# A change to a kernel

A Trainium2 kernel in Tile. Each change is traced through the code before it is run; then its result is given, and at the end why.

## The inputs

From the reference program:

~~~python
kernel_name = 'mk_conv_seq_d4_conv_nchw256_6ddeb5'
~~~

The reference program's inputs, by name, type and shape:

~~~text
x: float32 [16, 256, 28, 28]
L0_conv_weights: float32 [256, 256, 3, 3]
L0_conv_gamma: float32 [256]
L0_conv_beta: float32 [256]
L1_conv_a_move: float32 [256]
L1_conv_a_alpha1: float32 [256]
L1_conv_a_alpha2: float32 [256]
L1_conv_a_w: float32 [256, 256, 3, 3]
L1_conv_a_bn1: float32 [4, 256]
L1_conv_a_bn2: float32 [4, 256]
L1_conv_a_scale: float32 [256]
L1_conv_a_se_w1: float32 [32, 256]
L1_conv_a_se_b1: float32 [32]
L1_conv_a_se_w2: float32 [256, 32]
L1_conv_a_se_b2: float32 [256]
L1_conv_f_move: float32 [256]
L1_conv_f_alpha2: float32 [256]
L1_conv_f_w: float32 [256, 256]
L1_conv_f_bn1: float32 [4, 256]
L1_conv_f_bn2: float32 [4, 256]
L1_conv_f_scale: float32 [256]
L1_conv_f_se_w1: float32 [32, 256]
L1_conv_f_se_b1: float32 [32]
L1_conv_f_se_w2: float32 [256, 32]
L1_conv_f_se_b2: float32 [256]
L2_conv_w1: float32 [256, 256, 3, 3]
L2_conv_w2: float32 [256, 256, 3, 3]
L2_conv_g1: float32 [256]
L2_conv_b1: float32 [256]
L2_conv_g2: float32 [256]
L2_conv_b2: float32 [256]
L2_conv_g3: float32 [256]
L2_conv_b3: float32 [256]
L2_conv_a1: float32 [256]
L2_conv_a2: float32 [256]
L2_conv_a3: float32 [256]
L3_conv_Wq: float32 [64, 256]
L3_conv_Wk: float32 [64, 256]
L3_conv_Wv: float32 [64, 256]
L3_conv_Wp: float32 [256, 64]
~~~

## The kernel

This version passes the check below. Parts that the changes do not touch are left out, as marked.

~~~python
from contextlib import ExitStack
import concourse.bass as bass
import concourse.tile as tile
from concourse import mybir
from concourse.masks import make_identity
from concourse._compat import with_exitstack
F32 = mybir.dt.float32
FR = mybir.dt.float32r
BF16 = mybir.dt.bfloat16
I16 = mybir.dt.int16
I32 = mybir.dt.int32
AF = mybir.ActivationFunctionType
ALU = mybir.AluOpType
AX = mybir.AxisListType
ET = mybir.EngineType
PSUM = bass.MemoryType.PSUM
P = 128
B = 16
S = 28
N = S * S
HN = N // 2
HR = S // 2
K9 = 256 * 9
# ... lines 24 to 29 stand in the diff
VECS = (
    ["g0", "b0", "a_move", "a_alpha1", "a_alpha2"]
    + [f"a_bn1_{i}" for i in range(4)] + [f"a_bn2_{i}" for i in range(4)]
    + ["a_scale", "a_se_b2", "f_move", "f_alpha2"]
    + [f"f_bn1_{i}" for i in range(4)] + [f"f_bn2_{i}" for i in range(4)]
    + ["f_scale", "f_se_b2", "g1", "b1", "g2", "b2", "g3", "b3", "a1", "a2", "a3"]
)
@with_exitstack
def conv_seq_kernel(ctx: ExitStack, tc: tile.TileContext, d: dict, out: bass.AP):
    nc = tc.nc
    V, A, T = nc.vector, nc.scalar, nc.tensor
    const = ctx.enter_context(tc.tile_pool(name="const", bufs=1))
    wpool = ctx.enter_context(tc.tile_pool(name="wpool", bufs=1))
    small = ctx.enter_context(tc.tile_pool(name="small", bufs=3))
    xpool = ctx.enter_context(tc.tile_pool(name="xpool", bufs=1))
    dram = ctx.enter_context(tc.tile_pool(name="dram", bufs=1, space=bass.MemoryType.DRAM))
    vec = const.tile([P, len(VECS), 2], F32, name="vec")
    nc.sync.dma_start(out=vec, in_=d["vecs"])
    def pv(name):
# ... lines 49 to 70 stand in the diff
        V.tensor_tensor(o, a, b, op)
        return o
    def inv_std(name, var):
        v, r, t = vtile(name + "_v"), vtile(name + "_r"), vtile(name + "_t")
        V.tensor_scalar(v, var, EPS, None, ALU.add)
        A.activation(t, v, AF.Sqrt)
        V.reciprocal(r, t)
        tt(t, r, r, ALU.mult)
        tt(t, t, v, ALU.mult)
        V.tensor_scalar(t, t, -0.5, 1.5, ALU.mult, ALU.add)
        return tt(r, r, t, ALU.mult)
    def affine(name, inv, gamma, beta, mean):
        s, c = vtile(name + "_s"), vtile(name + "_c")
        tt(s, gamma, inv, ALU.mult)
        tt(c, mean, s, ALU.mult)
        tt(c, beta, c, ALU.subtract)
        return s, c
    def load_taps(pool, src, k, g, tag="st", bufs=2):
        st = pool.tile([P, 3, 256], F32, tag=tag, name="st", bufs=bufs)
        nc.sync.dma_start(out=st, in_=src[k, :, 3 * g:3 * g + 3, :])
        return st
    def packed_weights(pool, **kw):
# ... lines 93 to 100 stand in the diff
            n = chunks.index((k, g))
# ... lines 102 to 118 stand in the diff
                T.matmul(part[:, mo:mo + 1], lhsT=ab[:, mo * P:(mo + 1) * P], rhs=ones, start=True, stop=True)
            if k == 0 and g == 0:
                V.tensor_scalar(total, part, 1.0 / K9, None, ALU.mult)
            else:
                V.scalar_tensor_tensor(total, part, 1.0 / K9, total, ALU.mult, ALU.add)
        return [[lambda c=c, f=f: f(*c) for c in chunks] for f in (sign, add_up)]
    def both(first, second):
        def run(f, s):
            f()
            s()
        return [lambda f=f, s=s: run(f, s) for f, s in zip(first, second)]
    def split2(dsts, st):
# ... lines 131 to 167 stand in the diff
        m, v = vtile(name + "_m"), vtile(name + "_var")
        for k in range(2):
            mv = small.tile([P, 2], F32, tag="mv", name="mv")
            V.bn_aggr(mv, st[:, k].rearrange("p c s -> p (c s)"))
            V.tensor_copy(m[:, k:k + 1], mv[:, 0:1])
            V.tensor_copy(v[:, k:k + 1], mv[:, 1:2])
        return m, v
    def sign_bn(name, sf, m, v, gamma, beta):
        t = vtile(name + "_sv")
        tt(t, sf, sf, ALU.mult)
        tt(t, t, v, ALU.mult)
        r = inv_std(name, t)
        tt(r, r, sf, ALU.mult)
        return affine(name, r, gamma, beta, m)
    def combine(name, a, f, c=0.0):
# ... lines 183 to 189 stand in the diff
    x2d = [dram.tile([P, 2, N], F32, name=f"x2d_{b}") for b in range(B)]
    x2 = [None] * B
    def room_x2(b, pool=xpool, bufs=3):
        x2[b] = pool.tile([P, 2, N], F32, tag="x2", name=f"x2_{b}", bufs=bufs)
    def load_x2(b, *room):
        room_x2(b, *room)
        nc.sync.dma_start(out=x2[b], in_=x2d[b])
    with tc.tile_pool(name="ps_conv", bufs=3, space=PSUM) as psc, \
            tc.tile_pool(name="ps_sm", bufs=2, space=PSUM) as pss:
# ... lines 199 to 212 stand in the diff
                xs[b] = ph.tile([P, 2, N], F32, tag="xs", name=f"xs{b}", bufs=4)
                nc.sync.dma_start(out=xs[b], in_=d["x"][b])
# ... lines 215 to 234 stand in the diff
                st = ph.tile([P, 3, 256], F32, tag="st", name="st", bufs=2)
                nc.sync.dma_start(out=st, in_=d["w1"][k, :, c::3, :])
                V.tensor_scalar(st, st, -1.0, 1.0, ALU.max, ALU.min)
                a, s, m = (quarter(t)[:, 0:256] for t in ("t1", "up", "vp"))
                tt(a, st[:, 0, :], st[:, 2, :], ALU.add)
                tt(s, a, st[:, 1, :], ALU.add)
                tt(m, a, st[:, 1, :], ALU.subtract)
                for u, (w, f) in enumerate(((st[:, 0, :], 1.0), (s, 0.5), (m, 0.5), (st[:, 2, :], 1.0))):
                    hi, lo = (x[:, k, c, u, :] for x in w1)
                    A.activation(hi, w, AF.Copy, scale=f)
                    V.scalar_tensor_tensor(lo, w, f, hi.bitcast(F32), ALU.mult, ALU.subtract)
            def fw_step():
                st = ph.tile([P, 3, 256], F32, tag="st", name="stf", bufs=2)
# ... lines 248 to 275 stand in the diff
            zb1 = tt(vtile("zb1"), bi0, pv("a_move"), ALU.add)
            ra1, ra2, rf2 = (combine("r" + q, pv(q), -1.0, 1.0) for q in ("a_alpha1", "a_alpha2", "f_alpha2"))
            ns1, ns3, nc3, nbi0 = (combine(q, v, -1.0) for q, v in (("ns1", s1), ("ns3", s3), ("nc3", c3), ("nbi0", bi0)))
            zb2 = tt(vtile("zb2"), c2, pv("f_move"), ALU.add)
            mix_x, mix_y, mix_c, s24 = (const.tile([P, 2, 2], F32, name=n) for n in ("mix_x", "mix_y", "mix_c", "s24"))
            w_1, w_2, b_1 = (ph.tile(sh, F32, name=n) for sh, n in (([P, 2, P], "se1"), ([P, 256], "se2"), ([64, 1], "seb")))
            hidden = [ph.tile([P, 2], F32, name=f"hidden{i}") for i in range(3)]
            for t in (w_1, w_2, *hidden):
                nc.gpsimd.memset(t, 0.0)
            for g, (q, scale, shift, s_) in enumerate((("a", pv("a_scale"), bi0, s2), ("f", pv("f_scale"), c2, s4))):
                V.tensor_scalar(mix_x[:, g], scale, 1.0 / N, None, ALU.mult)
                V.tensor_scalar(mix_y[:, g], scale, -1.0 / N, 1.0 / N, ALU.mult, ALU.add)
                tt(mix_c[:, g], scale, shift, ALU.mult)
                V.tensor_copy(s24[:, g], s_)
                rows = slice(32 * g, 32 * g + 32)
                nc.sync.dma_start(out=w_1[:, :, rows], in_=d[f"se1_{q}"])
                nc.sync.dma_start(out=w_2[rows], in_=d[f"se2_{q}"])
                nc.sync.dma_start(out=b_1[rows], in_=d[f"seb_{q}"])
            def hidden_sums(p):
                ps = pss.tile([P, 2], F32, tag="sm", name="hid")
                for k in range(2):
                    T.matmul(ps, lhsT=w_1[:, k, :], rhs=p[:, :, k], start=(k == 0), stop=(k == 1))
                return [ps[32 * g:32 * g + 32, g:g + 1] for g in range(2)]
# ... lines 299 to 305 stand in the diff
                    sums[t] = [small.tile([P, 2, 2], F32, tag=q, name=f"{q}{t}", bufs=4) for q in ("sx", "sy")]
                    for g in range(2):
                        if not 0 <= t - 1 - g < B:
                            for v in sums[t]:
                                nc.gpsimd.memset(v[:, g], 0.0)
                return sums[t]
            def full(tag, name, bufs):
                return ph.tile([P, N], F32, tag=tag, name=name, bufs=bufs)
            def relu_neg(ap, bias=0.0, scale=-1.0):
                r = full("rn", "rn", 4)
                A.activation(r if len(ap.shape) == 2 else halves(r), ap, AF.Relu, bias=bias, scale=scale)
                return r
            def enter(b):
                sx = sums_of(b + 1)[0][:, 0]
                for k in range(2):
                    x = xs[b][:, k, :]
                    V.scalar_tensor_tensor(
                        x, ns[b][:, k, :], sc0[:, k:k + 1], x, ALU.mult, ALU.add, accum_out=sx[:, k:k + 1]
                    )
                    A.activation(inner(pads[b % 2], k), img(x), AF.Sign, bias=zb1[:, k:k + 1], saturate=False)
            def transform(b):
                rows = pads[b % 2].rearrange("p k (i two) c -> p k two i c", two=2)
                e, o = rows[:, :, 0], rows[:, :, 1]
                e0, e1, o0, o1 = e[:, :, 0:HR], e[:, :, 1:HR + 1], o[:, :, 0:HR], o[:, :, 1:HR + 1]
                terms = (
                    (e0, e1, ALU.subtract), (o0, e1, ALU.add), (e1, o0, ALU.subtract), (o0, o1, ALU.subtract)
                )
                for pair in ((1, 2), (0, 3)):
# ... lines 334 to 340 stand in the diff
                    r = relu_neg(x, nbi0[:, k:k + 1])
                    V.scalar_tensor_tensor(x, r, ra1[:, k:k + 1], x, ALU.mult, ALU.add)
            def conv(b, mo, u, ps):
                n = 0
                for k in range(2):
                    for w in w1:
                        for c in range(3):
# ... lines 348 to 354 stand in the diff
                            n += 1
            ys, us = {}, {}
            pairs = {}
            def conv_pair(b, mo, i, u):
                if i == 0:
                    pairs[b, mo, u > 0 and u < 3] = conv_ps()
                conv(b, mo, u, pairs[b, mo, u > 0 and u < 3][:, i, :HN])
            def sum_pair(b, mo):
                ps = pairs.pop((b, mo, True))
                t1, up, vp = quarter("t1"), quarter("up"), quarter("vp")
                A.activation(t1, ps[:, 0, :HN], AF.Identity, bias=c1[:, mo:mo + 1], scale=s1[:, mo:mo + 1])
                V.scalar_tensor_tensor(up, ps[:, 1, :HN], s1[:, mo:mo + 1], t1, ALU.mult, ALU.add)
                V.scalar_tensor_tensor(vp, ps[:, 1, :HN], ns1[:, mo:mo + 1], t1, ALU.mult, ALU.add)
                pairs[b, mo] = (up, vp)
            def rows_out(b, mo):
                ps = pairs.pop((b, mo, False))
                up, vp = pairs.pop((b, mo))
                y = full("yu", f"y{b}_{mo}", 6)
                ys[b, mo] = y
                two = y.rearrange("p (a two b) -> p two a b", two=2, b=S)
                for i, (t, s) in enumerate(((up, s1), (vp, ns1))):
                    V.scalar_tensor_tensor(
                        two[:, i], ps[:, i, :HN].rearrange("p (a b) -> p a b", b=S), s[:, mo:mo + 1],
                        t.rearrange("p (a b) -> p a b", b=S), ALU.mult, ALU.add,
                    )
                pairs[b, mo] = relu_neg(y)
            def prelu_out(b, mo):
                y = ys[b, mo]
                V.scalar_tensor_tensor(
                    y, pairs.pop((b, mo)), ra2[:, mo:mo + 1], y, ALU.mult, ALU.add,
                    accum_out=sums_of(b + 1)[1][:, 0, mo:mo + 1],
                )
            def gates_hidden(t):
                x, y = sums_of(t)
                p, r = (small.tile([P, 2, 2], F32, tag=f"g{i}", name=f"g{i}") for i in range(2))
                tt(p, x, mix_x, ALU.mult)
                tt(r, y, mix_y, ALU.mult)
                tt(p, p, r, ALU.add)
                h = hidden[t % 3]
                for g, ps in enumerate(hidden_sums(p)):
                    rows = slice(32 * g, 32 * g + 32)
                    A.activation(h[rows, g:g + 1], ps, AF.Relu, bias=b_1[rows])
                return h
            def gates(h):
                ps = pss.tile([P, 2, 2], F32, tag="sm", name="gate")
# ... lines 400 to 402 left out
                for i, b2 in enumerate((pv("a_se_b2"), pv("f_se_b2"))):
                    for k in range(2):
                        A.activation(g[:, i, k:k + 1], ps[:, k, i:i + 1], AF.Sigmoid, bias=b2[:, k:k + 1])
                return tt(g, g, s24, ALU.mult)
            z2 = [None] * B
            def branch1_a(b, g):
                for k in range(2):
                    y = ys[b, k]
                    A.activation(y, y, AF.Identity, bias=ones, scale=g[:, k:k + 1])
            def branch1_b(b):
                sv = sums_of(b + 2)[0][:, 1]
                room_x2(b)
                z2[b] = ph.tile([P, 2, N], FR, tag="z2", name=f"z2_{b}", bufs=1)
                for k in range(2):
                    v = x2[b][:, k, :]
                    V.scalar_tensor_tensor(
                        v, xs[b][:, k, :], bi0[:, k:k + 1], ys.pop((b, k)), ALU.add, ALU.mult,
                        accum_out=sv[:, k:k + 1],
                    )
                    A.activation(z2[b][:, k, :], v, AF.Sign, bias=zb2[:, k:k + 1])
            def conv1x1(b):
                for mo in range(2):
                    ps = conv_ps()
# ... lines 426 to 438 left out
            def unit_a(b):
                for mo in range(2):
                    m, ps = slice(mo, mo + 1), us[b, mo][:, :, :HN]
                    u = full("yu", f"u{b}_{mo}", 6)
                    if b == B - 1 and mo == 1:
                        V.tensor_scalar(halves(u), ps, s3[:, m], c3[:, m], ALU.mult, ALU.add)
                    else:
                        A.activation(halves(u), ps, AF.Identity, bias=c3[:, m], scale=s3[:, m])
                    us[b, mo] = (u, relu_neg(ps, nc3[:, m], ns3[:, m]))
            def unit_b(b):
                su = sums_of(b + 2)[1][:, 1]
                for mo in range(2):
                    u, r = us[b, mo]
                    V.scalar_tensor_tensor(
                        u, r, rf2[:, mo:mo + 1], u, ALU.mult, ALU.add, accum_out=su[:, mo:mo + 1]
                    )
            def branch2(b, g):
                for k in range(2):
                    v = x2[b][:, k, :]
                    V.scalar_tensor_tensor(v, us.pop((b, k))[0], g[:, k:k + 1], v, ALU.mult, ALU.add)
                    for i in range(2):
                        V.bn_stats(stats[:, k, 2 * b + i, :], v[:, i * HN:(i + 1) * HN])
                nc.gpsimd.dma_start(out=x2d[b], in_=x2[b])
            w2a = [packed_weights(wpool, tag="wa"), None]
            steps = both(*sign_weights(ph, w2a, d["w2a"], sf1, pss, spare_dve=True))[:5]
            enter(0)
            transform(0)
            for b in range(B + 2):
                now, one, two, ahead = b < B, 0 <= b - 1 < B, 0 <= b - 2 < B, b + 1 < B
                if now:
                    for i, u in enumerate((1, 2)):
# ... lines 470 to 495 left out
                if b + 2 < B:
                    load_x(b + 2, True)
# ... lines 498 to 504 left out
                if now:
                    sum_pair(b, 1)
                    for i, u in enumerate((0, 3)):
# ... lines 508 to 514 left out
                    prelu_out(b, 1)
                if b >= 2 and steps:
                    steps.pop(0)()
        ppool = ctx.enter_context(tc.tile_pool(name="ppool", bufs=1))
        pt = [ppool.tile([P, 2, N], F32, name=f"p_{b}") for b in range(B)]
# ... lines 520 to 576 stand in the diff
            tt(bg3, bg3, cc, ALU.add)
            A.activation(small.tile([P, 2], F32, tag="mv", name="e"), sg3, AF.Exp, scale=0.0)
    wqk = const.tile([P, 2, P], F32, name="wqk")
    wv = const.tile([P, 2, 64], F32, name="wv")
    wp = const.tile([P, 256], F32, name="wp")
# ... lines 582 to 585 left out
    va = [const.tile([MC, NC_, P], F32, tag=f"pad{i}", name=f"va{i}") for i in range(2)]
    for i in range(2):
        nc.gpsimd.memset(va[i][:, :, 64:P], 1.0)
    worst = const.tile([P, 4 * B], F32, name="worst")
    nc.gpsimd.memset(worst, 0.0)
    xd = [dram.tile([P, 2, N], F32, name=f"xd_{b}") for b in range(B)]
    finish = (sg3, bg3, pt, x2d, x2, load_x2, xd)
    attend_unshifted(tc, d, out, wqk, wv, wp, va, worst, pv, finish)
    w1_, ok, flag = (small.tile([P, 1], t, name=n) for t, n in ((F32, "w1_"), (F32, "ok"), (I32, "flag")))
    V.tensor_reduce(w1_, worst, AX.X, ALU.add)
    V.tensor_scalar(ok, w1_, LIMIT, None, ALU.is_le)
    with tc.tile_pool(name="ps_ok", bufs=1, space=PSUM) as pool:
        count = pool.tile([P, 1], F32, name="count")
        T.matmul(count[0:1, :], lhsT=ok, rhs=ones, start=True, stop=True)
        V.tensor_scalar(flag[0:1, :], count[0:1, :], -1.0, float(P), ALU.mult, ALU.add)
    again = nc.values_load(flag[0:1, 0:1], min_val=0, max_val=P)
    with tc.If(again > 0):
# ... lines 603 to 605 left out
def halves(ap):
    return ap.rearrange("p (h n) -> p h n", h=2)
def project_v(nc, pool, v_, x, wv):
    ps = two_banks(pool, "mi")
# ... lines 610 to 615 left out
    nc.scalar.copy(v_[:, :, 0:64], ps[:MC, 0, :NC_ * 64].rearrange("p (c r) -> p c r", r=64))
@with_exitstack
def attend_unshifted(ctx, tc, d, out, wqk, wv, wp, va, worst, pv, finish):
    nc = tc.nc
    V, A, T = nc.vector, nc.scalar, nc.tensor
    sg3, bg3, x, x2d, x2, load_x2, xd = finish
    ph = ctx.enter_context(tc.tile_pool(name="ph3", bufs=1))
    pssc = ctx.enter_context(tc.tile_pool(name="ps_sc", bufs=2, space=PSUM))
# ... lines 624 to 626 left out
    ones = ph.tile([MC, 64], F32, name="ones64")
    nc.gpsimd.memset(ones, 1.0)
    na3 = ph.tile([P, 2], F32, name="na3")
    V.tensor_scalar(na3, pv("a3"), -1.0, 1.0, ALU.mult, ALU.add)
    def buf(name, bufs, dt=F32, shape=(P, 2, HN)):
        return ph.tile(list(shape), dt, tag=name, name=name, bufs=bufs)
    def one_bank(pool, tag):
        return pool.tile([P, 512], F32, tag=tag, name=tag)
    def finish_a(b, n=slice(0, N)):
        for k in range(2):
            v = x[b][:, k, n]
            A.activation(v, v, AF.Identity, bias=bg3[:, k:k + 1], scale=sg3[:, k:k + 1])
            if b < 3:
                V.tensor_tensor(v, v, x2[b][:, k, n], ALU.add)
        if b >= 3:
            nc.gpsimd.dma_start(out=x[b], in_=x2d[b], accum_op=ALU.add)
    def finish_b(b, n=slice(0, N)):
        for k in range(2):
            if n.start == 0:
                rls[k] = buf(f"rl{k}", 1, shape=(P, N))
            A.activation(rls[k][:, n], x[b][:, k, n], AF.Relu, scale=-1.0)
    def finish_c(b, n=slice(0, N)):
        for k in range(2):
            v = x[b][:, k, n]
            V.scalar_tensor_tensor(v, rls[k][:, n], na3[:, k:k + 1], v, ALU.mult, ALU.add)
        if n.stop == N:
# ... lines 653 to 655 left out
    def queries_keys(b):
        ps = two_banks(psmi, "mi")
        q, k_ = qs[b], ks[b] = buf("q", 2, shape=(P, HN)), buf("k", 2)
# ... lines 659 to 664 left out
        A.copy(k_[64:P], ps[64:P, :, :HN])
        for h in range(2):
            A.copy(q[64 * h:64 * h + 64], ps[0:64, h, :HN])
        V.tensor_copy(k_[0:64], ps[64:P, :, :HN])
    es, sums = {}, {}
    def scores(b, c):
        ps, k_ = two_banks(pssc, "sc"), ks[b].rearrange("p h n -> p (h n)")
        for h in range(2):
            rows = slice(64 * h, 64 * h + 64)
            T.matmul(
                ps[:MC, h, :HN], lhsT=k_[rows, c * MC:(c + 1) * MC], rhs=qs[b][rows], start=True, stop=True
            )
        e = es[b, c] = buf("es", 7, shape=(MC, 2, HN))
        A.activation(e, ps[:MC, :, :HN], AF.Exp, scale=0.125)
    def sum_up(b, *cs):
        for c in cs:
            late, e = c > 3, es[b, c]
            if c in (1, 5):
                sums[b, late] = buf(f"sum{c}", 2, shape=(MC, 2, HN))
# ... lines 684 to 696 left out
    os, dns = [None] * B, [None] * B
    def take_values(b, n=slice(0, HN)):
        if n.start == 0:
            os[b] = (buf("o", 2, shape=(P, HN)), buf("r", 2, shape=(P, HN)))
        A.copy(os[b][0][:, n], avs[b][:, n])
    def denominators(b):
        dns[b] = one_bank(pssm, "sm")
        parts = [sums[b, False], sums[b, True], es[b, NC_ - 1]] if b == B - 1 else [sums[b, True]]
        for i, e in enumerate(parts):
            side_by_side(dns[b], ones, e, i == 0, i == len(parts) - 1)
# ... lines 707 to 716 stand in the diff
            for k in range(2):
                T.matmul(
                    ps[:MC, c * 64:(c + 1) * 64], lhsT=x[b][:, k, c * MC:(c + 1) * MC], rhs=wv[:, k, :],
                    start=(k == 0), stop=(k == 1),
                )
        A.copy(va[b % 2][:, :, 0:64], ps[:MC, :NC_ * 64].rearrange("p (c r) -> p c r", r=64))
    def project(b, mo, ps=None, n=slice(0, HN)):
        ps = ps or two_banks(psmi, "mi")
        for h in range(2):
            rows = slice(64 * h, 64 * h + 64)
            T.matmul(
                ps[:, h, n], lhsT=wp[rows, mo * P:(mo + 1) * P], rhs=os[b][0][rows, n], start=True, stop=True
            )
        v = halves(x[b][:, mo, :])[:, :, n]
        V.tensor_tensor(v, ps[:, :, n], v, ALU.add)
    def store(b, mo=slice(0, 2)):
        nc.sync.dma_start(out=out[b][:, mo], in_=x[b][:, mo])
    for b in range(3):
        load_x2(b)
    for h in range(2):
        for step in (finish_a, finish_b, finish_c):
            step(0, slice(h * HN, h * HN + HN))
# ... lines 739 to 744 left out
    with tc.manual_schedule(engines={ET.PE, ET.Activation, ET.DVE, ET.Pool}):
        for b in range(B):
            last = b == B - 1
            if b > 1:
                project(b - 2, 0)
            scores(b, 1)
            sum_up(b, 1)
            scores(b, 2)
            if b > 0:
# ... lines 754 to 766 stand in the diff
                if b > 0:
                    sum_all(b - 1)
            if b + 2 < B:
                finish_c(b + 2)
            scores(b, 4)
            scores(b, 5)
            if b > 1:
                project(b - 2, 1)
                store(b - 2)
# ... lines 776 to 781 stand in the diff
                denominators(b - 1)
                invert(b - 1)
            scores(b, 6)
            if last:
                project(b - 1, 0)
# ... lines 787 to 790 left out
            if last:
                project(b - 1, 1)
                store(b - 1)
            else:
                take_values(b)
                if b > 0:
                    normalize(b - 1)
        b = B - 1
        denominators(b)
        pss = [two_banks(pssc, "sc") for mo in range(2)]
        parts = [slice(0, HN // 2), slice(HN // 2, HN)]
        for n in parts:
            take_values(b, n)
# ... lines 804 to 809 stand in the diff
            store(b, slice(mo, mo + 1))
@with_exitstack
def attend_shifted(ctx, tc, d, out, wqk, wv, wp, va, xd):
    nc = tc.nc
    V, A, T = nc.vector, nc.scalar, nc.tensor
    ph = ctx.enter_context(tc.tile_pool(name="ph4", bufs=1))
    pssc = ctx.enter_context(tc.tile_pool(name="ps_sc", bufs=2, space=PSUM))
    psav = ctx.enter_context(tc.tile_pool(name="ps_av", bufs=1, space=PSUM))
    psmi = ctx.enter_context(tc.tile_pool(name="ps_mi", bufs=1, space=PSUM))
    ident = ph.tile([P, P], F32, name="ident")
    make_identity(nc, ident)
    qk = [ph.tile([65, 2, N], F32, name=f"qk{i}") for i in range(2)]
# ... lines 822 to 824 left out
    x2 = [None] * B
    def load(b):
        x2[b] = ph.tile([P, 2, N], F32, tag="x", name=f"x_{b}", bufs=5)
        nc.sync.dma_start(out=x2[b], in_=xd[b])
    def qkv(b):
        q, k_, v_ = qa[b % 2], ka[b % 2], va[b % 2]
        ps = two_banks(psmi, "mi")
        for k in range(2):
            for h in range(2):
                T.matmul(
                    ps[:, h, :HN], lhsT=wqk[:, k, :], rhs=x2[b][:, k, h * HN:(h + 1) * HN],
                    start=(k == 0), stop=(k == 1),
                )
        A.copy(halves(q[0:64, :]), ps[0:64, :, :HN])
        V.tensor_copy(halves(k_[0:64, :]), ps[64:P, :, :HN])
        project_v(nc, psmi, v_, x2[b], wv)
    def row_max(b):
        q, k_ = qa[b % 2], ka[b % 2]
        nm = ph.tile([MC, NC_], F32, tag="nm", name="nm", bufs=2)
# ... lines 844 to 852 left out
    def put_max(b, nm):
        q = qa[b % 2]
        ps = two_banks(psav, "av")
# ... lines 856 to 860 left out
        A.copy(q[64:65, 0:4 * MC], ps[64:65, 0, 0:4 * MC])
        V.tensor_copy(q[64:65, 4 * MC:N], ps[64:65, 1, 0:3 * MC])
    def attend(b):
# ... lines 864 to 866 left out
        def scores(c):
# ... lines 868 to 873 left out
            es[c] = ph.tile([MC, 2, HN], F32, tag="es", name="es", bufs=3)
            A.activation(es[c], ps[:MC, :, :HN], AF.Exp, scale=0.125)
# ... lines 876 to 883 left out
        r = ph.tile([64, 2, HN], F32, tag="r", name="r", bufs=1)
        o = ph.tile([64, 2, HN], F32, tag="o", name="o", bufs=1)
        V.reciprocal(r, av[64:P, :, :HN])
        V.tensor_tensor(o, av[0:64, :, :HN], r, ALU.mult)
        return o
    def project(b, o):
        for mo in range(2):
# ... lines 891 to 895 left out
            x = halves(x2[b][:, mo, :])
            V.tensor_tensor(x, ps[:, :, :HN], x, ALU.add)
        nc.sync.dma_start(out=out[b], in_=x2[b])
# ... lines 899 to 913 left out
def kernel(**inputs):
# ... lines 915 to 921 left out
    def rows(w):
        return w.reshape(w.shape[0], 2, P).transpose(2, 1, 0)
# ... lines 924 to 926 left out
    for v in VECS:
# ... lines 928 to 932 left out
        cols.append(a if i is None else a[i])
    arrays = {
        "x": get("x").reshape(B, 2, P, N).transpose(0, 2, 1, 3),
        "vecs": np.stack([c.reshape(2, P).T for c in cols], axis=1),
        "w0": taps(get("L0_conv_weights")),
        "w1": taps(get(L1 + "a_w")),
        "fw": rows(get(L1 + "f_w")),
        "w2a": taps(get(L2 + "w1")),
        "w2b": taps(get(L2 + "w2")),
        "wqk": np.concatenate([rows(get(L3 + "Wq")), rows(get(L3 + "Wk"))], axis=2),
        "wv": rows(get(L3 + "Wv")),
        "wp": get(L3 + "Wp").T,
    }
    for q in ("a", "f"):
        arrays[f"se1_{q}"] = rows(get(f"{L1}{q}_se_w1"))
# ... lines 948 to 951 left out
    for name, a in arrays.items():
        a = np.ascontiguousarray(a)
        feed[f"in_{name}_dram"] = a
        d[name] = nc.dram_tensor(f"in_{name}_dram", a.shape, mybir.dt.from_np(a.dtype), kind="ExternalInput").ap()
# ... lines 956 to 961 left out
~~~

## The check

Each version is built for the chip and then run in the instruction-level simulator with its race detector on. The run must end, and the outputs must be finite and agree with the reference within bounds. A version can fail by a data race, a semaphore race, a deadlock, NaN or inf, wrong values, a read of memory that it has not written, or a refusal by the build. The simulator fills memory that was never written with NaN and refuses most reads of bytes that still belong to an earlier tile. Tile gives a tile its slot at its first write; tiles of one tag take their slots in the order in which the code first writes them, while other ready work may be reordered; a deadlock over slots is found when the kernel is built. The race detector takes semaphore waits and drains, with what follows from them, as order. Queue order serves between TensorE's matmuls and transposes, except in the row-tile case below; on another engine it does not order a compute instruction's write after an earlier compute instruction's read, whatever the distance. It also counts as data races, when nothing orders them, two engines on one PSUM bank and 32-partition quadrant, reads included; two matmuls from different row tiles of one tiling mode into one bank and quadrant; and two Pool instructions in which different Q7 cores both read or both write the same 16 partitions, the cores being counted from each operand's start partition. A wait on an engine's compute instruction covers its earlier compute instructions. Most reads of SBUF or PSUM bytes last written under another tensor's name are refused, padding included.

## Change 1, to the kernel above

~~~diff
--- before.py
+++ after.py
@@ -24,6 +24,11 @@
 MC = 112
 NC_ = N // MC
 EPS = 1e-5
+BR = 16
+BN = BR * S
+NBLK = B * (S + 1) // BR
+RING = 3
+RROWS = RING * (S + 1)
 PACK = 4095.0
 ROUND = 1.5 * 2**23
 LIMIT = 1e18
@@ -49,22 +54,15 @@
         return vec[:, VECS.index(name), :]
     ones = const.tile([P, 1], F32, name="ones")
     nc.gpsimd.memset(ones, 1.0)
-    pads = [const.tile([P, 2, S + 2, S + 2], BF16, tag=f"pad{i}", name=f"pad{i}") for i in range(2)]
-    for p in pads:
-        nc.gpsimd.memset(p, 0.0)
-    def float_pads(pool, tag):
-        ps = [pool.tile([P, 2, S + 2, S + 2], FR, tag=f"{tag}{i}", name=f"fpad{i}") for i in range(2)]
-        for p in ps:
-            nc.gpsimd.memset(p.bitcast(F32), 0.0)
-        return ps
+    def ring_tile(pool, tag):
+        t = pool.tile([P, 2, RROWS + BR + 2, S + 2], FR, tag=tag, name="ring")
+        nc.gpsimd.memset(t[:, :, 0::S + 1, :].bitcast(F32), 0.0)
+        for c in (0, S + 1):
+            nc.gpsimd.memset(t[:, :, :, c:c + 1].bitcast(F32), 0.0)
+        return t
     CHUNKS = [(k, g) for g in range(3) for k in range(2)]
-    eye = wpool.tile([P, P], F32, tag="wa", name="eye")
-    make_identity(nc, eye)
     unpack = [wpool.tile([P, P], FR, name=f"unpack{i}") for i in range(2)]
-    for u, f in zip(unpack, (-PACK, 1.0)):
-        V.tensor_scalar(u, eye, f, None, ALU.mult)
     rounding = const.tile([P, 1], F32, name="rounding")
-    nc.gpsimd.memset(rounding, ROUND)
     def vtile(name):
         return const.tile([P, 2], F32, name=name)
     def tt(o, a, b, op):
@@ -93,8 +91,9 @@
         return pool.tile([P, 5, 3, P], FR, name="wpk", **kw)
     def plain_weights(pool, **kw):
         return pool.tile([P, 3, 256], FR, name="wpl", **kw)
-    def sign_weights(pool, dst, src, total, acc, stage=("st", 2), spare_dve=False):
+    def sign_weights(pool, dst, src, total, acc, stage=("st", 2), spare_dve=False, tmp=None, ab_tag="rn"):
         chunks = CHUNKS
+        tmp = tmp or pool
         sts = {}
         def sign(k, g):
             st = sts[k, g] = load_taps(pool, src, k, g, *stage)
@@ -102,17 +101,18 @@
             if n == 5:
                 A.activation(dst[1], st, AF.Sign, saturate=False)
                 return
-            sg = pool.tile([P, 3, 256], BF16, tag="t1", name="sg", bufs=2)
+            sg = tmp.tile([P, 3, 256], BF16, tag="t1", name="sg", bufs=2)
             A.activation(sg, st, AF.Sign, saturate=False)
             V.scalar_tensor_tensor(dst[0][:, n], sg[:, :, P:], PACK, sg[:, :, 0:P], ALU.mult, ALU.add)
         def add_up(k, g):
             st = sts.pop((k, g))
-            ab = pool.tile([P, 256], F32, tag="ab", name="ab", bufs=2)
             if spare_dve:
+                ab = st[:, 0, :]
                 A.activation(st, st, AF.Abs)
-                nc.gpsimd.tensor_tensor(ab, st[:, 0, :], st[:, 1, :], ALU.add)
+                nc.gpsimd.tensor_tensor(ab, ab, st[:, 1, :], ALU.add)
                 nc.gpsimd.tensor_tensor(ab, ab, st[:, 2, :], ALU.add)
             else:
+                ab = tmp.tile([P, 256], F32, tag=ab_tag, name="ab", bufs=4 if ab_tag == "rn" else 2)
                 V.tensor_reduce(ab, st.rearrange("p t o -> p o t"), AX.X, ALU.add, apply_absolute_value=True)
             part = acc.tile([P, 2], F32, tag="sm", name="sumabs")
             for mo in range(2):
@@ -131,37 +131,69 @@
         V.tensor_scalar(st, st, -1.0, 1.0, ALU.max, ALU.min)
         A.copy(dsts[0], st)
         tt(dsts[1], st, dsts[0].bitcast(F32), ALU.subtract)
-    def sign_conv(pss, pad, w, temp):
-        def product(ps, h, lhsT, n, t, start, stop, again=False):
+    def sign_layer(ring, w, temp, sign, post, steps):
+        pss = [None] * NBLK
+        bs = [None] * NBLK
+        def product(j, mo, lhsT, n, t, start, stop, again=False):
             k, g = CHUNKS[n]
             r, c = divmod(3 * g + t, 3)
+            r += BR * j % RROWS
             T.matmul(
-                ps[:, h, :HN].rearrange("p (a b) -> p a b", b=S), lhsT=lhsT,
-                rhs=pad[:, k, r + h * HR:r + h * HR + HR, c:c + S], start=start, stop=stop,
-                skip_group_check=again,
+                pss[j][:, mo, :BN].rearrange("p (a b) -> p a b", b=S), lhsT=lhsT,
+                rhs=ring[:, k, r:r + BR, c:c + S], start=start, stop=stop, skip_group_check=again,
             )
-        bs = [None, None]
-        for h in range(2):
+        def packed(j):
+            pss[j] = conv_ps()
             for n in range(5):
                 for t in range(3):
-                    product(pss[0], h, w[0][:, n, t, :], n, t, n + t == 0, n + t == 6)
-            r, bs[h] = temp("t1"), temp("up", FR)
-            A.activation(r, pss[0][:, h, :HN], AF.Identity, bias=rounding, scale=1.0 / PACK)
-            V.tensor_scalar(bs[h], r, -ROUND, None, ALU.add)
-        for h in range(2):
+                    product(j, 0, w[0][:, n, t, :], n, t, n + t == 0, n + t == 6)
+            r, bs[j] = temp("t1"), temp("up", FR)
+            A.activation(r, pss[j][:, 0, :BN], AF.Identity, bias=rounding, scale=1.0 / PACK)
+            V.tensor_scalar(bs[j], r, -ROUND, None, ALU.add)
+        def plain(j):
             for mo in range(2):
                 for t in range(3):
-                    product(pss[mo], h, w[1][:, t, mo * P:(mo + 1) * P], 5, t, mo == 1 and t == 0, False, mo == 0)
-        for h in range(2):
+                    product(j, mo, w[1][:, t, mo * P:(mo + 1) * P], 5, t, mo == 1 and t == 0, False, mo == 0)
             for mo in range(2):
                 T.matmul(
-                    pss[mo][:, h, :HN], lhsT=unpack[mo], rhs=bs[h], start=False, stop=True,
-                    skip_group_check=(mo == 0),
+                    pss[j][:, mo, :BN], lhsT=unpack[mo], rhs=bs[j], start=False, stop=True, skip_group_check=(mo == 0)
                 )
+        count = 0
+        def parts(j):
+            nonlocal count
+            at, out = BR * j, []
+            while at < BR * (j + 1):
+                i, r0 = divmod(at, S + 1)
+                r1 = min(S, r0 + BR * (j + 1) - at)
+                if r1 > r0:
+                    out.append((count, i, r0, r1, (at - BR * j) * S))
+                    count += 1
+                at += max(r1 - r0, 1) if r0 < S else 1
+            return out
+        def sign_image(i):
+            at = i % RING * (S + 1) + 1
+            for r0, r1 in ((0, BR + 1), (BR + 1, S)) if i == 0 else ((0, S),):
+                sign(i, slice(r0, r1), lambda k: ring[:, k, at + r0:at + r1, 1:S + 1])
+            if i and i % RING == 0:
+                sign(i, slice(0, BR + 1), lambda k: ring[:, k, RROWS + 1:RROWS + BR + 2, 1:S + 1])
+        done = 0
+        with tc.manual_schedule(engines={ET.PE, ET.Activation, ET.DVE}):
+            for j in range(NBLK + 1):
+                if j == 0:
+                    sign_image(0)
+                if j < NBLK:
+                    packed(j)
+                if j > 0:
+                    plain(j - 1)
+                    post(j - 1, pss[j - 1], parts(j - 1))
+                while done + 1 < B and (j == 0 if done + 1 < RING else (done + 1 - RING) * (S + 1) + S <= BR * j - 1):
+                    done += 1
+                    sign_image(done)
+                if j >= 2 and steps:
+                    steps.pop(0)()
+        assert done == B - 1 and not steps
     def inner(pad, k, r0=0, r1=S):
         return pad[:, k, 1 + r0:1 + r1, 1:S + 1]
-    def row_parts(first):
-        return ((0, HR + 1), (HR + 1, S)) if first else ((0, S),)
     def img(ap):
         return ap.rearrange("p (a b) -> p a b", b=S)
     def mean_var(name, st):
@@ -183,7 +215,8 @@
         v = vtile(name)
         V.tensor_scalar(v, a, f, c, ALU.mult, ALU.add)
         return v
-    stats = const.tile([P, 2, 2 * B, 6], F32, name="stats")
+    PARTS = NBLK + B - 2
+    stats = const.tile([P, 2, PARTS, 6], F32, name="stats")
     sf0, sf1, sf2 = vtile("sf0"), vtile("sf1"), vtile("sf2")
     w0 = [packed_weights(wpool, tag="wa"), None]
     n0d = [dram.tile([P, 2, N], I16, name=f"n0d_{b}") for b in range(B)]
@@ -199,14 +232,13 @@
         def conv_ps():
             return psc.tile([P, 2, 512], F32, tag="cv", name="cv")
         idle = const.tile([P, 512], BF16, name="idle")
-        nc.gpsimd.memset(idle[:, 2:], 0.0)
         def keep_busy(v, n):
             A.copy(idle[:, 0:2], v)
             ps = pss.tile([P, 512], F32, tag="sm", name="unused")
             for _ in range(n):
                 T.matmul(ps, lhsT=idle[:, 0:P], rhs=idle, start=True, stop=True)
         with tc.tile_pool(name="ph1", bufs=1) as ph:
-            pads0 = float_pads(ph, "vs")
+            ring = ring_tile(ph, "vs")
             w0[1] = plain_weights(ph, tag="z2", bufs=1)
             xs, ns = [None] * B, [None] * B
             def load_x(b, integers=False):
@@ -215,20 +247,32 @@
                 if integers:
                     ns[b] = ph.tile([P, 2, N], I16, tag="n", name=f"n{b}", bufs=2)
                     nc.sync.dma_start(out=ns[b], in_=n0d[b])
-            def sign0(b):
-                for r in row_parts(b == 0):
-                    for k in range(2):
-                        A.activation(
-                            inner(pads0[b % 2], k, *r), img(xs[b][:, k, :])[:, r[0]:r[1]], AF.Sign, saturate=False
-                        )
-            def quarter(tag, dt=F32):
-                return ph.tile([P, HN], dt, tag=tag, name=tag, bufs=2)
+            def sign0(b, rows, out):
+                for k in range(2):
+                    A.activation(out(k), img(xs[b][:, k, :])[:, rows], AF.Sign, saturate=False)
+                if rows.stop == S and b + 3 < B:
+                    load_x(b + 3)
+            def temp(tag, dt=F32):
+                return ph.tile([P, BN], dt, tag=tag, name=tag, bufs=2)
+            def quarter(tag):
+                return temp(tag)[:, 0:HN]
             signs, sums_ = sign_weights(ph, w0, d["w0"], sf0, pss, ("yu", 6))
             load_x(0)
-            sign0(0)
-            for s in signs:
-                s()
+            for i in range(3):
+                signs[i]()
             load_x(1)
+            for i in range(3, 6):
+                signs[i]()
+            load_x(2)
+            eye = ph.tile([P, P], F32, tag="rn", name="eye", bufs=4)
+            make_identity(nc, eye)
+            for u, f in zip(unpack, (-PACK, 1.0)):
+                begun = V.tensor_scalar(u, eye, f, None, ALU.mult).ins
+            nc.gpsimd.memset(rounding, ROUND)
+            nc.gpsimd.memset(idle[:, 2:], 0.0)
+            pads = [const.tile([P, 2, S + 2, S + 2], BF16, tag=f"pad{i}", name=f"pad{i}") for i in range(2)]
+            for p in pads:
+                nc.gpsimd.memset(p, 0.0)
             w1 = [ph.tile([P, 2, 3, 4, 256], FR, name=f"w1_{i}") for i in range(2)]
             fw = [ph.tile([P, 2, 256], FR, name=f"fw_{i}") for i in range(2)]
             def w1_step(k, c):
@@ -248,28 +292,25 @@
                 nc.sync.dma_start(out=st[:, 0:2, :], in_=d["fw"])
                 split2(fw, st[:, 0:2, :])
             steps = [lambda k=k, c=c: w1_step(k, c) for k in range(2) for c in range(3)] + [fw_step] + sums_
-            for b in range(B):
-                if b + 1 < B:
-                    sign0(b + 1)
-                if b + 2 < B:
-                    load_x(b + 2)
-                n = ph.tile([P, 2, N], I16, tag="n", name=f"n{b}", bufs=2)
-                pss_ = [conv_ps() for mo in range(2)]
-                sign_conv(pss_, pads0[b % 2], w0, quarter)
-                for mo, ps in enumerate(pss_):
-                    for h in range(2):
-                        V.bn_stats(stats[:, mo, 2 * b + h, :], ps[:, h, :HN])
-                    A.copy(halves(n[:, mo, :]), ps[:, :, :HN])
-                nc.gpsimd.dma_start(out=n0d[b], in_=n)
-                if b >= 2 and steps:
-                    steps.pop(0)()
+            def post0(j, ps, parts):
+                for at, b, r0, r1, p0 in parts:
+                    n = (r1 - r0) * S
+                    if r0 == 0:
+                        ns[b] = ph.tile([P, 2, N], I16, tag="n", name=f"n{b}", bufs=2)
+                    for mo in range(2):
+                        V.bn_stats(stats[:, mo, at, :], ps[:, mo, p0:p0 + n])
+                    A.copy(ns[b][:, :, r0 * S:r1 * S], ps[:, :, p0:p0 + n])
+                    if r1 == S:
+                        nc.gpsimd.dma_start(out=n0d[b], in_=ns[b])
+            sign_layer(ring, w0, temp, sign0, post0, steps)
             load_x(0, True)
             load_x(1, True)
-            s1, c1 = affine("abn1", inv_std("abn1", pv("a_bn1_3")), pv("a_bn1_0"), pv("a_bn1_1"), pv("a_bn1_2"))
-            s2, c2 = affine("abn2", inv_std("abn2", pv("a_bn2_3")), pv("a_bn2_0"), pv("a_bn2_1"), pv("a_bn2_2"))
-            s3, c3 = affine("fbn1", inv_std("fbn1", pv("f_bn1_3")), pv("f_bn1_0"), pv("f_bn1_1"), pv("f_bn1_2"))
-            s4, c4 = affine("fbn2", inv_std("fbn2", pv("f_bn2_3")), pv("f_bn2_0"), pv("f_bn2_1"), pv("f_bn2_2"))
-            cc = tt(vtile("cc"), c2, c4, ALU.add)
+            with tc.issue_after(begun):
+                s1, c1 = affine("abn1", inv_std("abn1", pv("a_bn1_3")), pv("a_bn1_0"), pv("a_bn1_1"), pv("a_bn1_2"))
+                s2, c2 = affine("abn2", inv_std("abn2", pv("a_bn2_3")), pv("a_bn2_0"), pv("a_bn2_1"), pv("a_bn2_2"))
+                s3, c3 = affine("fbn1", inv_std("fbn1", pv("f_bn1_3")), pv("f_bn1_0"), pv("f_bn1_1"), pv("f_bn1_2"))
+                s4, c4 = affine("fbn2", inv_std("fbn2", pv("f_bn2_3")), pv("f_bn2_0"), pv("f_bn2_1"), pv("f_bn2_2"))
+                cc = tt(vtile("cc"), c2, c4, ALU.add)
             m0, v0 = mean_var("l0", stats)
             keep_busy(m0, 16)
             sc0, bi0 = sign_bn("l0", sf0, m0, v0, pv("g0"), pv("b0"))
@@ -299,7 +340,7 @@
             for g, h in enumerate(hidden_sums(mix_c)):
                 rows = slice(32 * g, 32 * g + 32)
                 tt(b_1[rows], h, b_1[rows], ALU.add)
-            vs = [ph.tile([P, 4, 2, HR, S + 2], FR, tag=f"vs{i}", name=f"vs{i}") for i in range(2)]
+            vs = ph.tile([P, 2, 4, 2, HR, S + 2], FR, tag="vs", name="vs")
             sums = {}
             def sums_of(t):
                 if t not in sums:
@@ -334,7 +375,7 @@
                     for k in range(2) if b == 0 else (slice(0, 2),):
                         for u in pair:
                             x, y, op = terms[u]
-                            tt(vs[b % 2][:, u, k], x[:, k], y[:, k], op)
+                            tt(vs[:, b % 2, u, k], x[:, k], y[:, k], op)
             def residual(b):
                 for k in range(2):
                     x = xs[b][:, k, :]
@@ -348,7 +389,7 @@
                             T.matmul(
                                 ps.rearrange("p (a b) -> p a b", b=S),
                                 lhsT=w[:, k, c, u, mo * P:(mo + 1) * P],
-                                rhs=vs[b % 2][:, u, k, :, c:c + S],
+                                rhs=vs[:, b % 2, u, k, :, c:c + S],
                                 start=(n == 0),
                                 stop=(n == 11),
                             )
@@ -520,57 +561,49 @@
         with tc.tile_pool(name="ph2", bufs=1) as ph:
             w2b = [packed_weights(ph, tag="wb"), plain_weights(ph, tag="wbl")]
             w2a[1] = plain_weights(ph, tag="wal")
-            pads2 = float_pads(ph, "fpad")
+            ring = ring_tile(ph, "ring")
             def temp(tag, dt=F32):
-                return ph.tile([P, HN], dt, tag=tag, name=tag, bufs=2)
-            rest = [x[5] for x in sign_weights(ph, w2a, d["w2a"], sf1, pss, ("r", 3))]
+                return ph.tile([P, BN], dt, tag=tag, name=tag, bufs=2)
+            rest = [x[5] for x in sign_weights(ph, w2a, d["w2a"], sf1, pss, ("r", 2), ab_tag="ab")]
             rest[0]()
-            m, v = mean_var("l2a", stats)
+            m, v = mean_var("l2a", stats[:, :, 0:2 * B])
             keep_busy(m, 9)
             sg1, bg1 = affine("l2a", inv_std("l2a", v), pv("g1"), pv("b1"), m)
             order = [B - 3, B - 2, B - 1] + list(range(B - 3))
-            def sign2(i, x, scale, bias):
-                for r in row_parts(i == 0):
-                    for k in range(2):
-                        A.activation(
-                            inner(pads2[i % 2], k, *r), img(x[:, k, :])[:, r[0]:r[1]], AF.Sign,
-                            bias=bias[:, k:k + 1], scale=scale[:, k:k + 1], saturate=False,
-                        )
-            def sign2a(i):
-                sign2(i, x2[order[i]], sg1, bg1)
-                if 3 <= i + 2 < B:
-                    load_x2(order[i + 2])
+            def sign2(x, scale, bias, rows, out):
+                for k in range(2):
+                    A.activation(
+                        out(k), img(x[:, k, :])[:, rows], AF.Sign,
+                        bias=bias[:, k:k + 1], scale=scale[:, k:k + 1], saturate=False,
+                    )
+            for b in order[3:]:
+                x2[b] = pt[b]
+                nc.sync.dma_start(out=x2[b], in_=x2d[b])
             r1, r2 = combine("r1", pv("a1"), -1.0, 1.0), combine("r2", pv("a2"), -1.0, 1.0)
-            def conv2(i, b, w, beta):
-                pss_ = [conv_ps() for mo in range(2)]
-                sign_conv(pss_, pads2[i % 2], w, temp)
-                for mo, ps in enumerate(pss_):
-                    r = ph.tile([P, 2, HN], F32, tag="r", name="r", bufs=3)
-                    p = halves(pt[b][:, mo, :])
-                    last = i == B - 1 and mo == 1
-                    for h in (slice(0, 1), slice(1, 2)) if last else (slice(0, 2),):
-                        A.activation(r[:, h], ps[:, h, :HN], AF.Relu, scale=-1.0)
-                        V.scalar_tensor_tensor(
-                            p[:, h], r[:, h], beta[:, mo:mo + 1], ps[:, h, :HN], ALU.mult, ALU.add
-                        )
-                        for j in range(h.start, h.stop):
-                            V.bn_stats(stats[:, mo, 2 * b + j, :], p[:, j, :])
-            steps = [rest[1]] + both(*sign_weights(ph, w2b, d["w2b"], sf2, pss, ("r", 3)))
-            sign2a(0)
-            for i in range(B):
-                if i + 1 < B:
-                    sign2a(i + 1)
-                conv2(i, order[i], w2a, r1)
-                if i >= 2 and steps:
-                    steps.pop(0)()
+            def post2(order, beta):
+                def post(j, ps, parts):
+                    r = ph.tile([P, 2, BN], F32, tag="r", name="r", bufs=2)
+                    for mo in (slice(0, 1), slice(1, 2)) if j == NBLK - 1 else (slice(0, 2),):
+                        A.activation(r[:, mo], ps[:, mo, :BN], AF.Relu, scale=-1.0)
+                    for at, i, r0, r1, p0 in parts:
+                        n = (r1 - r0) * S
+                        for mo in range(2):
+                            p = pt[order[i]][:, mo, r0 * S:r1 * S]
+                            V.scalar_tensor_tensor(
+                                p, r[:, mo, p0:p0 + n], beta[:, mo:mo + 1], ps[:, mo, p0:p0 + n], ALU.mult, ALU.add
+                            )
+                            V.bn_stats(stats[:, mo, at, :], p)
+                return post
+            steps = [rest[1]] + both(*sign_weights(xpool, w2b, d["w2b"], sf2, pss, ("x2", 3), tmp=ph, ab_tag="ab"))
+            sign_layer(
+                ring, w2a, temp, lambda i, rows, out: sign2(x2[order[i]], sg1, bg1, rows, out), post2(order, r1), steps
+            )
             m, v = mean_var("l2b", stats)
             keep_busy(m, 9)
             sg2, bg2 = sign_bn("l2b", sf1, m, v, pv("g2"), pv("b2"))
-            sign2(0, pt[0], sg2, bg2)
-            for b in range(B):
-                if b + 1 < B:
-                    sign2(b + 1, pt[b + 1], sg2, bg2)
-                conv2(b, b, w2b, r2)
+            sign_layer(
+                ring, w2b, temp, lambda i, rows, out: sign2(pt[i], sg2, bg2, rows, out), post2(range(B), r2), []
+            )
             m, v = mean_var("l2c", stats)
             keep_busy(m, 16)
             sg3, bg3 = sign_bn("l2c", sf2, m, v, pv("g3"), pv("b3"))
@@ -707,10 +740,12 @@
     def invert(b, n=slice(0, HN)):
         V.reciprocal(os[b][1][:, n], dns[b][:, n])
     def normalize(b, n=slice(0, HN)):
-        (o, r), i = os[b], 4 * b + 2 * (n.start > 0)
+        o, r = os[b]
         V.tensor_tensor(o[:, n], o[:, n], r[:, n], ALU.mult)
-        for j, t in enumerate((dns[b], r)):
-            A.activation(buf("junk", 1, shape=(P, HN))[:, n], t[:, n], AF.Copy, accum_out=worst[:, i + j:i + j + 1])
+    def watch(b, n=slice(0, HN)):
+        for j, t in enumerate((dns[b], os[b][1])):
+            i = 4 * b + 2 * (n.start > 0) + j
+            A.activation(buf("junk", 1, shape=(P, HN))[:, n], t[:, n], AF.Copy, accum_out=worst[:, i:i + 1])
     def project_v(b):
         ps = one_bank(pssm, "sm")
         for c in range(NC_):
@@ -754,13 +789,12 @@
                 sum_up(b - 1, 6)
             scores(b, 3)
             sum_up(b, 2, 3)
+            if b > 1:
+                watch(b - 2)
             if b + 2 < B:
                 finish_b(b + 2)
             if last:
                 sum_all(b - 1)
-                denominators(b - 1)
-                invert(b - 1)
-                normalize(b - 1)
             else:
                 queries_keys(b + 1)
                 project_v(b + 1)
@@ -776,6 +810,11 @@
             sum_up(b, 5)
             if b + 3 < B:
                 finish_a(b + 3)
+            if last:
+                denominators(b - 1)
+                invert(b - 1)
+                normalize(b - 1)
+                watch(b - 1)
             for c in range(4):
                 values(b, c)
             if b > 0 and not last:
@@ -804,6 +843,7 @@
         for n in parts:
             invert(b, n)
             normalize(b, n)
+            watch(b, n)
             for mo in range(2):
                 project(b, mo, pss[mo], n)
         for mo in range(2):
~~~

### Trace

1. Hunks in order.
 - Constants: BR=16, BN=448, NBLK=16·29/16=29, RROWS=87.
 - `ring_tile` replaces the two padded FR images. `eye` and the `unpack`, `rounding`, `idle` and `pads` setup move into ph1.
 - `sign_weights`: new `tmp` and `ab_tag`; with `spare_dve`, `ab` is `st[:, 0, :]`.
 - `sign_conv` becomes `sign_layer`: PSUM tag "cv", one tile per block, manual order on PE, ACT and DVE.
 - `stats` grows to PARTS=43.
 - ph1: `sign0`, `temp`, `post0`, loads three images ahead, `issue_after(begun)`.
 - `vs` becomes one tile sharing tag "vs" with the ring.
 - ph2: ring, "r" at 2 bufs, x2 loaded into `pt`, `post2`, w2b staging in xpool tag "x2".
 - Attention: `watch` split from `normalize` and delayed; the last trip's denominators move later.

2. Ring geometry. `t` has 87+18=105 rows of 30. `0::S + 1` zeroes rows 0, 29, 58, 87; columns 0 and 29 are zeroed on every row. Image i sits at rows 29(i%3)+1 through +28. The matmul reads `r:r + BR` with r = 16j%87 + 0..2, at most 86+2+16=104 exclusive, which is inside 105.

3. Is every ring row written before it is read? Block 0 reads rows 0..17; `sign_image(0)` first writes 17 rows, 1..17. Images 1 and 2 are signed at j=0 after `packed(0)`, before block 1 reads 16..33. Image 3 needs 28 <= 16j-1, so j=2. Block 5 starts at 80 and reads 80..97; rows 88..104 were filled by image 3's copy at j=2. In general image i is signed at ceil(29(i-2)/16) and first read at j >= (29i-16)/16, at least one trip later. Image 15 arrives at j=24; block 27 starts at 84 and uses its copy. Block 28 starts at 13 and reads to row 30, image 13's old row, which is finite and feeds only the discarded separator output.

4. Does a new image overwrite a row still needed? Image i replaces i-3 only when 29(i-3)+28 <= 16j-1, after `plain(j-1)`. Blocks j and later start at row 16j, above that last row. For image 3 at j=2 the write is rows 1..28, while `plain(2)` reads 34..49. The copied rows were last read by block 5, long before image 6 at j=8. Closed; the tile dependencies order the ACT write after the PE reads.

5. Part count. Boundaries 16..448 number 28. One, 144=4·29+28, falls on a separator edge; none falls on an image start. Parts are 16+27=43, equal to `NBLK + B - 2`, so each statistics slot is written once and all are written. Counts are now unequal, multiples of 28. The six-number records must be weighted by `bn_aggr`; the Trainium skill does not say, and nothing printed shows equal weighting. `l2a` takes slots 0:32, those `branch2` writes.

6. PSUM. A "cv" tile is two banks, so 3·2+2=8. BN=448 fits one bank. Per bank: `packed` starts bank 0 and stops it at `n + t == 6`, `plain` adds to it without start and with `skip_group_check`, bank 1 starts at `mo == 1 and t == 0`, and the unpack matmuls add last to both, with the stop that ends bank 1. This matches the skill's PSUM page: first-matmul clearing is per bank, on the 32-partition quadrants written, and each bank has one start. The ACT read of bank 0 precedes the later matmuls by tile dependency. In the traced order only blocks j-1 and j overlap, within three slots. ACT copies and DVE statistics on one bank are tracked too.

7. Could "up" or "t1" deadlock in manual order? `bs[j]` lives until `plain(j)`, which follows `packed(j+1)`. A w1 step adds another "up" between. At j=2 the slots hold bs[2] and, once bs[1] is released by `plain(1)`, the step's s. s dies before bs[3]. Even if bs[3] had to wait on bs[2], PE's `packed(3)` and `plain(2)` do not need bs[3]. No cycle.

8. Could "r" at 2 bufs deadlock? `rest[0]` holds an `st` in "r" until `rest[1]`, popped at j=2 after `post(1)`. post(0) takes the other slot, and post(1) needs it again after post(0)'s DVE reads. Slots come from free ones, so that one serves; strict rotation would block on `st`, but allocation is described as a free pool. Closed on that basis.

9. xpool "x2": x2[13..15] are last read by signing at j=0; w2b staging starts at j=3. `tmp=ph` keeps "t1" and "ab" in ph2. `pt[b]` is loaded from x2d for order[3:], signed, copy included, and only then overwritten by post2, because outputs of image i follow its signing. Attention reloads x2 for b<3.

10. ph1 loads: "xs" has 4 slots; `load_x(b + 3)` needs b-1 gone, whose signs were issued. The copy for b%3==0 still finds xs[b] live. `ns` parts cover rows 0..27 before the DMA. Steps: 13 pops in 28 trips; ph2 has 7; the third call has none, so the assert holds.

11. Space. ph1 temps: 3 tags·2·224=+1344. "ab" gone: −2048. stats: 2·11·6·4=+528. "vs": ring 25200 fits in 26880, equal to the old 2·13440. Net −176 against a passing build. ph2: ring +10800, r −2240, temps +896, so about +9.5 KB. Sum: pt 100352, x2 18816, wpool 8704, ph2 about 55.4 KB, const about 16 KB, near 200 KB against about 208 KiB; room remains.

12. Operand legality and neighbours. `ab` in place on `st` runs on GpSimd in SBUF after ACT's abs, and the sign read comes earlier. post2's `scalar_tensor_tensor` has one PSUM input. `begun` is an early DVE instruction, so the NoSync edges point backward. `unpack`, `rounding`, `idle` and `pads` are written before their first reads.

13. `watch(b-2)` reads dns[b-2], made in trip b-1. The visible "sm" allocations, `project_v(b+1)` and dns[b-1], come after the watch. "r" has 2 bufs; invert(b-1) follows it. The last trip runs watch(13), then dns[14], watch(14); dns[15] comes after the loop. Columns reach 63 of 64. Lines 624 to 626 are left out, but even one "sm" slot works.

14. Forecast: no certain failure emerged. The riskiest access is a block straddling ring row 87, closed by `ring[:, k, RROWS + 1:RROWS + BR + 2, 1:S + 1]` being written trips earlier. Residual doubt is the weighting in `bn_aggr` and the "r" slot choice. A pass is expected.

Verdict before the run: it passes the check (chance of passing: 80 in 100).

### Result

The version passed the check.

## Why change 1 passed

A near version read memory that it had not written, or went out of bounds:

~~~text
RuntimeError: Attempt to read data for sbuf tensor stats_76 (id: 11) accessed memory that's partially uninitialized
~~~

From that version to this one:

~~~diff
--- before.py
+++ after.py
@@ -216,5 +216,5 @@
         V.tensor_scalar(v, a, f, c, ALU.mult, ALU.add)
         return v
-    PARTS = NBLK + B - 1
+    PARTS = NBLK + B - 2
     stats = const.tile([P, 2, PARTS, 6], F32, name="stats")
     sf0, sf1, sf2 = vtile("sf0"), vtile("sf1"), vtile("sf2")
~~~

The riskiest count is `PARTS = NBLK + B - 2`. `mean_var("l0", stats)`, and the l2b and l2c calls, read the whole `stats` tile, so every slot must have been written.

`parts(j)` gives one slot per run of image rows inside a block. NBLK is 29, so boundaries fall at 16 to 448, 28 of them. A boundary splits an image unless it lands on an image start or on its separator row. None lands on a start. One, 144 = 4·29 + 28, lands on a separator: there r0 = 28 and r1 = `min(S, ...)` = 28, so `if r1 > r0:` adds no part. That leaves 27 splits and 16 + 27 = 43 parts, which is 29 + 16 − 2. `count` restarts in each `sign_layer` call, so all three layers fill slots 0 to 42. The l2a call reads only `stats[:, :, 0:2 * B]`.

The near version differs only in `PARTS = NBLK + B - 1`, 44 slots. Slot 43 is then never written, and its run stopped with `sbuf tensor stats_76` "partially uninitialized". The message names the tensor; that the reader is `mean_var("l0", stats)` is likely, being the first whole read. The rule, from the check, is that a version can fail by a read of memory that it has not written.

The trace in hindsight. Step 5 decided it: it found 144 on a separator edge, counted 43 parts and matched that to the constant. 

Steps 5 and 8 rested on something not printed: the weighting inside `bn_aggr` (step 5) and the choice of a free slot for "r" (step 8). The pass settles for this check that unequal part lengths give statistics within the bounds, that "r" with 2 bufs builds, that the pools fit, and that the delayed `watch` orders cleanly. It settles nothing about a chip; that is not run.

To carry over. When images are cut into blocks that straddle them and each piece fills its own statistics slot, count the pieces by hand, including boundaries that fall on a separator row, and compare with the slots that a whole-tile read covers.
